# A change to a kernel

A Trainium2 kernel in Tile. Each change is traced through the code before it is run; then its result is given, and at the end why.

## The inputs

From the reference program:

~~~python
kernel_name = 'mk_xattn_ffn_d4_seqx_r8_f1ecb8'
~~~

The reference program's inputs, by name, type and shape:

~~~text
x: float32 [16, 64, 512]
ctx_4096: float32 [16, 64, 512]
L0_xattn_Wq: float32 [64, 64]
L0_xattn_bq: float32 [64]
L0_xattn_Wk: float32 [64, 64]
L0_xattn_bk: float32 [64]
L0_xattn_Wv: float32 [64, 64]
L0_xattn_bv: float32 [64]
L0_xattn_Wo: float32 [64, 64]
L0_xattn_bo: float32 [64]
L0_ffn_w_gate: float32 [256, 512]
L0_ffn_s_wgate: float32 [256]
L0_ffn_w_up: float32 [256, 512]
L0_ffn_s_wup: float32 [256]
L0_ffn_w_down: float32 [512, 256]
L0_ffn_s_wdown: float32 [512]
L0_ffn_inv_gate: float32 [512]
L0_ffn_inv_up: float32 [512]
L0_ffn_inv_inter: float32 [256]
L1_xattn_Wq: float32 [512, 4096]
L1_xattn_Wk: float32 [512, 1024]
L1_xattn_Wv: float32 [512, 1024]
L1_xattn_Wo: float32 [4096, 512]
L1_xattn_q_norm_w: float32 [128]
L1_xattn_k_norm_w: float32 [128]
L1_ffn_weight: float32 [512, 512]
L1_ffn_bias: float32 [512]
L2_xattn_Wq: float32 [512, 512]
L2_xattn_Wk: float32 [512, 128]
L2_xattn_Wv: float32 [512, 128]
L2_xattn_Wo: float32 [512, 512]
L2_ffn_A: float32 [64, 16, 512]
L2_ffn_B: float32 [64, 512, 16]
L2_ffn_Wr: float32 [64, 512]
L3_xattn_Wq: float32 [1536, 512]
L3_xattn_Wk: float32 [384, 512]
L3_xattn_Wv: float32 [384, 512]
L3_xattn_Wo: float32 [512, 1536]
L3_ffn_weight_q3: int32 [8192, 32]
L3_ffn_weight_ranges: float16 [8192, 2]
L3_ffn_bias: float16 [512]
~~~

## The kernel

This version passes the check below.

~~~python
from contextlib import ExitStack
import concourse.bass as bass
import concourse.tile as tile
from concourse import mybir
from concourse._compat import with_exitstack
from concourse.masks import make_identity
F32 = mybir.dt.float32
F16 = mybir.dt.float16
BF16 = mybir.dt.bfloat16
I32 = mybir.dt.int32
U32 = mybir.dt.uint32
AF = mybir.ActivationFunctionType
ALU = mybir.AluOpType
AX = mybir.AxisListType
P = 128
B, S, D = 16, 64, 512
NTOK = B * S
NT = NTOK // P
NC = D // P
LN_EPS = 1e-5
MAGIC = 12582912.0
LOWEST = -3.4e38
W_LEN = 5376
def bc(ap, axis, n):
    a = ap.unsqueeze(axis)
    shape = list(a.shape)
    shape[axis] = n
    return a.to_broadcast(shape)
def windows(ap, first, n_win, length):
    return bass.AP(
        tensor=ap.tensor,
        offset=ap.offset + first,
        ap=[list(ap.ap[0]), [1, n_win], [1, length]],
    )
PAGE = 2048
class Block:
    def __init__(self, ctx, tc):
        self.tc, self.nc = tc, tc.nc
        nc = self.nc
        self.ctx = ctx
        self.const = ctx.enter_context(tc.tile_pool(name="const", bufs=1))
        self.psum = ctx.enter_context(
            tc.tile_pool(name="psum", bufs=8, space=bass.MemoryType.PSUM)
        )
        self.ident = self.const.tile([P, P], F32, tag="ident", name="ident")
        make_identity(nc, self.ident)
        self.ident16 = self.const.tile([P, P], BF16, tag="ident16", name="ident16")
        nc.vector.tensor_copy(self.ident16, self.ident)
        self.mhalf = self.const.tile([P, 32], F32, tag="mhalf", name="mhalf")
        nc.gpsimd.memset(self.mhalf, -0.5)
        self.mmagic = self.const.tile([P, 1], F32, tag="mmagic", name="mmagic")
        nc.gpsimd.memset(self.mmagic, -MAGIC)
        self.x = [
            self.const.tile([P, D], F32, tag=f"x{t}", name=f"x{t}") for t in range(NT)
        ]
        self.kvT = self.const.tile([P, NC, NT, 4, S], F32, tag="kvT", name="kvT")
    def stream(self, c, t):
        return self.kvT[:, c, t, 1:3, :].rearrange("p b s -> p (b s)")
    def both(self, c, b):
        two = slice(2 * (b % 2), 2 * (b % 2) + 2)
        return self.kvT[:, c, b // 2, two, :].rearrange("p b s -> p (b s)")
    def context(self, c, b):
        return self.kvT[:, c, b // 2, 3 * (b % 2), :]
class Lane:
    def __init__(self, k, name, side, banks):
        self.k, self.tc, self.nc, self.name = k, k.tc, k.nc, name
        self.side, self.banks = side, banks
        self.small = self.pool(k.ctx, "small", 4)
    def pool(self, es, name, bufs=2):
        return es.enter_context(
            self.tc.tile_pool(
                name=f"{self.name}_{name}", bufs=bufs, side=self.side, reuse_waits="tile"
            )
        )
    def bank(self, shape, name, dtype=F32):
        return self.k.psum.tile(
            shape, dtype, tag=f"ps_{self.name}", bufs=self.banks, name=name
        )
    def pages(self, es):
        self.wpool = self.pool(es, "w", 4)
    def page(self, name, n):
        return self.wpool.tile([P, PAGE], F32, tag="w", name=name)[:, :n]
    def rsqrt(self, out, v):
        self.nc.gpsimd.tensor_tensor(out, v, self.k.mhalf[:, : v.shape[1]], ALU.pow)
    def layernorm(self, t, out):
        nc, x = self.nc, self.k.x[t]
        st = self.small.tile([P, 6], F32, tag="st", name="st")
        nc.vector.bn_stats(st, x)
        mv = self.small.tile([P, 2], F32, tag="mv", name="mv")
        nc.vector.bn_aggr(mv, st)
        rs = self.small.tile([P, 2], F32, tag="rs", name="rs")
        nc.vector.tensor_scalar_add(rs[:, 0:1], mv[:, 1:2], LN_EPS)
        self.rsqrt(rs[:, 1:2], rs[:, 0:1])
        nc.vector.tensor_scalar(out, x, mv[:, 0:1], rs[:, 1:2], ALU.subtract, ALU.mult)
    def transposed(self, src, n, name, dtype=F32):
        ps = self.bank([P, n, P], name, dtype)
        ident = self.k.ident if dtype == F32 else self.k.ident16
        for c in range(n):
            self.nc.tensor.transpose(ps[:, c, :], src[:, c * P : (c + 1) * P], ident)
        return ps
    def add_to(self, t, ps):
        self.nc.vector.tensor_tensor(self.k.x[t], self.k.x[t], ps, ALU.add)
class Normed:
    def __init__(self, ln, pool, tiles):
        self.ln, self.pool, self.tiles = ln, pool, tiles
        self.n_norm = self.n_tr = 0
        self.xn = {}
    def norm(self, t):
        xn = self.pool.tile([P, D], F32, tag="xn", name="xn", bufs=2)
        self.ln.layernorm(t, xn)
        self.xn[t] = xn
    def turn(self, t):
        ps = self.ln.transposed(self.xn.pop(t), NC, "ps_xT")
        self.ln.nc.scalar.copy(
            self.ln.k.kvT[:, :, t, 1:3, :].rearrange("p c b s -> p c (b s)"), ps
        )
    def need(self, i):
        n = len(self.tiles)
        while self.n_norm < min(i + 3, n) or self.n_tr < min(i + 2, n):
            if self.n_norm < n and self.n_norm < self.n_tr + 2:
                self.norm(self.tiles[self.n_norm])
                self.n_norm += 1
            else:
                self.turn(self.tiles[self.n_tr])
                self.n_tr += 1
class Need:
    def __init__(self, n, rate):
        self.n, self.rate = n, rate
def ticks(units, steps, gate=lambda unit: None):
    for n in range(len(units) + max(lag for lag, _, _ in steps)):
        if n < len(units):
            need = gate(units[n])
            if need is not None:
                yield need
        for lag, step, cost in steps:
            if 0 <= n - lag < len(units):
                step(units[n - lag])
                yield cost
class WindowAttention:
    WIN, LEFT, NH = 16, 8, 32
    NG = 4
    def __init__(self, es, ln, ctx_in, wt, bias):
        self.ln, self.ctx_in = ln, ctx_in
        k, nc = ln.k, ln.nc
        NH = self.NH
        pool = ln.pool(es, "l0c", 1)
        self.group = pool.tile([P, 2, NH], F32, tag="group", name="group")
        nc.gpsimd.memset(self.group, 0.0)
        self.spread = pool.tile([P, 2 * P], F32, tag="spread", name="spread")
        for i in range(2):
            nc.vector.tensor_reduce(
                self.group[:, i, 16 * i : 16 * (i + 1)],
                k.ident.rearrange("p (h d) -> p h d", d=8),
                AX.X,
                ALU.add,
            )
        for w in range(self.NG):
            rows = slice(w * NH, (w + 1) * NH)
            nc.vector.tensor_copy(
                self.spread[rows].rearrange("p (h d) -> p h d", d=8),
                bc(k.ident[rows, rows], 2, 8),
            )
        self.wbd = pool.tile([P, 4, P], F32, tag="wbd", name="wbd")
        nc.gpsimd.memset(self.wbd, 0.0)
        self.bcol = pool.tile([P, 4], F32, tag="bcol", name="bcol")
        for r in range(2):
            rows = slice(r * S, (r + 1) * S)
            nc.sync.dma_start(self.wbd[rows, :, rows], wt)
            nc.sync.dma_start(self.bcol[rows, :], bias)
    def run(self, tiles, n_sums):
        with ExitStack() as es:
            self.pool = self.ln.pool(es, "l0a", 1)
            yield from self.weights(tiles)
            for i, t in enumerate(tiles):
                yield from self.output(i, t, n_sums)
    def inputs(self, t):
        ln, nc, pool, LEFT = self.ln, self.ln.nc, self.pool, self.LEFT
        cn = pool.tile([P, D], F32, tag="cn", name="cn")
        nc.sync.dma_start(cn, self.ctx_in[t * P : (t + 1) * P, :])
        xn = pool.tile([P, D], F32, tag="xn", name="xn")
        ln.layernorm(t, xn)
        qs = pool.tile([P, D], F32, tag="qs", name="qs", bufs=2)
        kp = pool.tile([P, D + self.WIN], F32, tag="kp", name="kp", bufs=2)
        vp = pool.tile([P, D + self.WIN], F32, tag="vp", name="vp", bufs=2)
        for pad in (kp, vp):
            nc.gpsimd.memset(pad[:, :LEFT], 0.0)
            nc.gpsimd.memset(pad[:, LEFT + D :], 0.0)
        for j, (src, dst) in enumerate(
            ((xn, qs), (cn, kp[:, LEFT : LEFT + D]), (cn, vp[:, LEFT : LEFT + D]))
        ):
            ps = ln.bank([P, D], "ps_qkv")
            nc.tensor.matmul(ps, lhsT=self.wbd[:, j, :], rhs=src, start=True, stop=True)
            nc.scalar.activation(dst, ps, AF.Identity, bias=self.bcol[:, j : j + 1])
        return qs, kp, vp
    def products(self, name):
        return self.pool.tile([P, self.NG, D], F32, tag="prod", name=name, bufs=2)
    def weights(self, tiles):
        ln, nc, pool = self.ln, self.ln.nc, self.pool
        WIN, NH, NG = self.WIN, self.NH, self.NG
        self.kept = []
        for t in tiles:
            self.kept.append(self.inputs(t))
            yield 3.0
        dots = pool.tile([P, WIN // NG, D], F32, tag="dots", name="dots")
        for g in range(WIN // NG):
            ps = ln.bank([P, D], "ps_dot")
            for i, (qs, kp, _) in enumerate(self.kept):
                prod = self.products("prod")
                nc.vector.tensor_tensor(
                    prod, bc(qs, 1, NG), windows(kp, g * NG, NG, D), ALU.mult
                )
                for w in range(NG):
                    nc.tensor.matmul(
                        ps[w * NH : (w + 1) * NH],
                        lhsT=self.group[:, i, :],
                        rhs=prod[:, w, :],
                        start=i == 0,
                        stop=i == 1,
                    )
                yield 2.6
            nc.scalar.copy(dots[:, g, :], ps)
        self.att = pool.tile([P, WIN // NG, D], F32, tag="att", name="att")
        es_of = {}
        for c in range(NC + 1):
            if c < NC:
                ps = ln.bank([P, WIN, NH], "ps_dotT")
                for g in range(WIN // NG):
                    nc.tensor.transpose(
                        ps[:, g * NG : (g + 1) * NG, :].rearrange("p w h -> p (w h)"),
                        dots[:, g, c * P : (c + 1) * P],
                        ln.k.ident,
                    )
                e = pool.tile([P, WIN, NH], F32, tag="e", name="e", bufs=2)
                mx = ln.small.tile([P, NH], F32, tag="mx0", name="mx0")
                nc.vector.tensor_reduce(mx, ps.rearrange("p w h -> p h w"), AX.X, ALU.max)
                nc.vector.tensor_tensor(e, ps, bc(mx, 1, WIN), ALU.subtract)
                nc.scalar.activation(e, e, AF.Exp, scale=8.0**-0.5)
                sm = ln.small.tile([P, NH], F32, tag="sm0", name="sm0")
                nc.vector.tensor_reduce(sm, e.rearrange("p w h -> p h w"), AX.X, ALU.add)
                nc.vector.reciprocal(sm, sm)
                nc.gpsimd.tensor_tensor(e, e, bc(sm, 1, WIN), ALU.mult)
                es_of[c] = e
                yield 2.3
            if c > 0:
                ps = ln.transposed(
                    es_of[c - 1].rearrange("p w h -> p (w h)"), WIN // NG, "ps_att"
                )
                nc.scalar.copy(self.att[:, :, (c - 1) * P : c * P], ps)
                yield 0.5
    def output(self, i, t, n_sums):
        ln, nc = self.ln, self.ln.nc
        NH, NG = self.NH, self.NG
        n_groups = self.WIN // NG
        vp = self.kept[i][2]
        po = None
        sums = []
        def project(last):
            nonlocal po
            first = po is None
            if first:
                po = ln.bank([P, D], "ps_o")
            nc.tensor.matmul(
                po, lhsT=self.wbd[:, 3, :], rhs=sums.pop(0), start=first, stop=last
            )
        acc = None
        for g in range(n_groups):
            pv = self.products("pv")
            pss = []
            for w in range(NG):
                rows = slice(w * NH, (w + 1) * NH)
                ps = ln.bank([P, D], "ps_exp")
                nc.tensor.matmul(
                    ps,
                    lhsT=self.spread[rows, i * P : (i + 1) * P],
                    rhs=self.att[rows, g, :],
                    start=True,
                    stop=True,
                )
                pss.append(ps)
            for w, ps in enumerate(pss):
                o = g * NG + w
                nc.vector.tensor_tensor(pv[:, w, :], ps, vp[:, o : o + D], ALU.mult)
            nc.gpsimd.tensor_tensor(pv[:, 0:2, :], pv[:, 0:2, :], pv[:, 2:4, :], ALU.add)
            if g % (n_groups // n_sums) == 0:
                acc = self.pool.tile([P, D], F32, tag="acc", name="acc", bufs=2)
                nc.gpsimd.tensor_tensor(acc, pv[:, 0, :], pv[:, 1, :], ALU.add)
            else:
                nc.gpsimd.tensor_tensor(acc, acc, pv[:, 0, :], ALU.add)
                nc.gpsimd.tensor_tensor(acc, acc, pv[:, 1, :], ALU.add)
            yield 3.0
            if sums:
                project(False)
            if (g + 1) % (n_groups // n_sums) == 0:
                sums.append(acc)
        yield 2.0
        project(True)
        x = ln.k.x[t]
        nc.vector.scalar_tensor_tensor(x, po, self.bcol[:, 3:4], x, ALU.add, ALU.add)
class Int8Ffn:
    IN, H = 512, 256
    QMAX, LIMIT = 127.0, 10.0
    def __init__(self, es, ln, w_gu, w_down, rows):
        self.ln, nc = ln, ln.nc
        pool = ln.pool(es, "l0w", 1)
        w = pool.tile([P, 3072], F32, tag="w", name="w_l0f")
        self.wgu = w[:, 0:2048].rearrange("p (c j n) -> p c j n", c=NC, j=2)
        self.wd = w[:, 2048:3072].rearrange("p (c n) -> p c n", c=2)
        nc.sync.dma_start(w[:, 0:2048], w_gu)
        nc.sync.dma_start(w[:, 2048:3072], w_down)
        rv = pool.tile([P, sum(r.shape[0] for r in rows)], F32, tag="rv", name="rv")
        at = 0
        self.vec = []
        for r in rows:
            n = r.shape[0]
            nc.sync.dma_start(rv[:, at : at + n], r.partition_broadcast(P))
            self.vec.append(rv[:, at : at + n])
            at += n
    def run(self, tiles):
        with ExitStack() as es:
            yield from self.steps(tiles, self.ln.pool(es, "l0f"))
    def steps(self, tiles, pool):
        ln, k, nc = self.ln, self.ln.k, self.ln.nc
        IN, H, QMAX, LIMIT = self.IN, self.H, self.QMAX, self.LIMIT
        wgu, wd = self.wgu, self.wd
        inv_gate, inv_up, s_wgate, s_wup, inv_inter, s_wdown = self.vec
        normed = Normed(ln, pool, tiles)
        kept = {}
        def scaled(src, inv, n, tag, engine):
            xs = pool.tile([P, n], F32, tag=f"xs{tag}", name="xs")
            engine.tensor_tensor(xs, src, inv, ALU.mult)
            sc = ln.small.tile([P, 2], F32, tag=f"sc{tag}", name="sc", bufs=6)
            nc.vector.tensor_reduce(sc[:, 0:1], xs, AX.X, ALU.max, apply_absolute_value=True)
            nc.vector.tensor_scalar(
                sc[:, 0:1], sc[:, 0:1], 1.0 / QMAX, 1e-8, ALU.mult, ALU.max
            )
            nc.vector.reciprocal(sc[:, 1:2], sc[:, 0:1])
            nc.vector.tensor_scalar(xs, xs, sc[:, 1:2], MAGIC, ALU.mult, ALU.add)
            return xs, sc[:, 0:1]
        def integers(xs, n, tag):
            ps = ln.transposed(xs, n // P, "ps_q")
            qT = pool.tile([P, n // P, P], F32, tag=f"qT{tag}", name="qT")
            nc.scalar.activation(qT, ps, AF.Identity, bias=k.mmagic)
            nc.gpsimd.tensor_scalar(qT, qT, QMAX, -QMAX, ALU.min, ALU.max)
            return qT
        def norm(t):
            xb = pool.tile([P, IN], BF16, tag="xb", name="xb")
            ln.layernorm(t, xb)
            kept[t] = [
                scaled(xb, inv, IN, str(j), nc.gpsimd) for j, inv in enumerate((inv_gate, inv_up))
            ]
        def turn(t):
            kept[t] = [(integers(xs, IN, str(j)), sc) for j, (xs, sc) in enumerate(kept[t])]
        def hidden(t):
            out = []
            for j, sw in enumerate((s_wgate, s_wup)):
                qT, sc = kept[t][j]
                ps = ln.bank([P, H], "ps_gu")
                for c in range(NC):
                    nc.tensor.matmul(
                        ps,
                        lhsT=qT[:, c, :],
                        rhs=wgu[:, c, j, :],
                        start=c == 0,
                        stop=c == NC - 1,
                    )
                o = pool.tile([P, H], F32, tag=f"o{j}", name="o")
                nc.vector.scalar_tensor_tensor(o, ps, sc, sw, ALU.mult, ALU.mult)
                out.append(o)
            gate, up = out
            sg = pool.tile([P, H], F32, tag="sg", name="sg")
            nc.scalar.activation(sg, gate, AF.Exp, scale=-1.0)
            nc.vector.tensor_scalar_add(sg, sg, 1.0)
            nc.vector.reciprocal(sg, sg)
            nc.vector.tensor_tensor(gate, gate, sg, ALU.mult)
            nc.vector.tensor_tensor(gate, gate, up, ALU.mult)
            inter = pool.tile([P, H], BF16, tag="inter", name="inter")
            nc.vector.tensor_scalar(inter, gate, LIMIT, -LIMIT, ALU.min, ALU.max)
            kept[t] = scaled(inter, inv_inter, H, "i", nc.vector)
        def turn_hidden(t):
            xs, sc = kept[t]
            kept[t] = integers(xs, H, "i"), sc
        def down(t):
            qT, sc = kept.pop(t)
            ps = ln.bank([P, D], "ps_dn")
            for c in range(2):
                nc.tensor.matmul(
                    ps, lhsT=qT[:, c, :], rhs=wd[:, c, :], start=c == 0, stop=c == 1
                )
            y = pool.tile([P, D], F32, tag="y", name="y")
            nc.vector.scalar_tensor_tensor(y, ps, sc, s_wdown, ALU.mult, ALU.mult)
            nc.gpsimd.tensor_tensor(k.x[t], k.x[t], y, ALU.add)
        yield from ticks(
            tiles,
            [
                (0, norm, 5.0),
                (2, hidden, 4.0),
                (1, turn, 1.0),
                (6, normed.turn, 0.5),
                (4, down, 1.0),
                (3, turn_hidden, 0.5),
                (5, normed.norm, 1.5),
            ],
        )
class Attention:
    G = 4
    def __init__(self, ln, pool, hd):
        self.ln, self.nc, self.pool, self.hd = ln, ln.nc, pool, hd
        self.scale = hd**-0.5
    def weights(self, qT, kT):
        nc, ln = self.nc, self.ln
        ps = ln.bank([P, 4, P], "ps_s")
        for i in range(4):
            nc.tensor.matmul(
                ps[:, i, :],
                lhsT=qT[:, i // 2, 2 * (i % 2) : 2 * (i % 2) + 2, :].rearrange(
                    "p g s -> p (g s)"
                ),
                rhs=kT[:, i // 2, :],
                start=True,
                stop=True,
            )
        mx = ln.small.tile([P, 4], F32, tag="mx", name="mx")
        nc.vector.tensor_reduce(mx, ps, AX.X, ALU.max)
        nc.vector.tensor_scalar_mul(mx, mx, -self.scale)
        p = self.pool.tile([P, 4, P], F32, tag="p", name="p", bufs=2)
        sm = ln.small.tile([P, 4], F32, tag="sm", name="sm")
        for i in range(4):
            nc.scalar.activation(
                p[:, i, :],
                ps[:, i, :],
                AF.Exp,
                bias=mx[:, i : i + 1],
                scale=self.scale,
                accum_out=sm[:, i : i + 1],
            )
        nc.vector.reciprocal(sm, sm)
        nc.gpsimd.tensor_tensor(p, p, bc(sm, 2, P), ALU.mult)
        return p
    def turned(self, p):
        ps = self.ln.transposed(p.rearrange("p i n -> p (i n)"), 4, "ps_pT")
        pT = self.pool.tile([P, 2, 2 * P], F32, tag="pT", name="pT")
        self.nc.vector.tensor_copy(
            pT.rearrange("p b n -> p (b n)"), ps.rearrange("p i n -> p (i n)")
        )
        return pT
    def values(self, pT, v):
        ps = self.ln.bank([self.hd, 2, self.G, S], "ps_a")
        for j in range(2):
            self.nc.tensor.matmul(
                ps[:, j, :, :], lhsT=v[:, j, :], rhs=pT[:, j, :], start=True, stop=True
            )
        return ps
    def project(self, t, chunks, wo):
        ps = self.ln.bank([P, D], "ps_wo")
        for g, a in enumerate(chunks):
            self.nc.tensor.matmul(
                ps, lhsT=a, rhs=wo[:, g, :], start=g == 0, stop=g == len(chunks) - 1
            )
        self.ln.add_to(t, ps)
def normed_attention(ln, groups, rates, w_in, norms):
    k, nc = ln.k, ln.nc
    HD, NKV = 128, 8
    with ExitStack() as es:
        wpool = ln.pool(es, "l1w")
        pool = ln.pool(es, "l1a")
        at = Attention(ln, pool, HD)
        G = at.G
        nw = pool.tile([P, 2], F32, tag="nw", name="nw", bufs=1)
        nc.sync.dma_start(nw, norms)
        nqk = pool.tile([P, 1], F32, tag="nqk", name="nqk", bufs=1)
        nc.vector.tensor_tensor(nqk, nw[:, 0:1], nw[:, 1:2], ALU.mult)
        NQ, NKVW = NC * G * HD, NC * 2 * HD
        w_qkv, w_o, kept = {}, {}, {}
        def qkv_weights(n):
            if n < NKV * len(groups) and n not in w_qkv:
                w = wpool.tile([P, NQ + NKVW], F32, tag="qkv", name=f"l1a_w{n}")
                nc.sync.dma_start(w, w_in[n % NKV, :, : NQ + NKVW])
                w_qkv[n] = (
                    w[:, :NQ].rearrange("p (c n) -> p c n", c=NC),
                    w[:, NQ:].rearrange("p (c n) -> p c n", c=NC),
                )
        def out_weights(n):
            if n >= 0 and n not in w_o:
                w = wpool.tile([P, G * D], F32, tag="o", name=f"l1a_o{n}")
                nc.sync.dma_start(w, w_in[n % NKV, :, NQ + NKVW :])
                w_o[n] = w.rearrange("p (g n) -> p g n", g=G)
        qkv_weights(0)
        def keys_values(u):
            n, t = u
            if t == groups[n // NKV][0]:
                qkv_weights(n + 1)
                out_weights(n - 1)
            ps = ln.bank([P, 2, 2, HD], "ps_kv")
            for j in range(2):
                for c in range(NC):
                    nc.tensor.matmul(
                        ps[:, j, :, :],
                        lhsT=k.both(c, 2 * t + j),
                        rhs=w_qkv[n][1][:, c, :],
                        start=c == 0,
                        stop=c == NC - 1,
                    )
            sq = pool.tile([P, 6, HD], F32, tag="sq", name="sq", bufs=1)
            nc.scalar.activation(sq[:, 4:6, :], ps[:, :, 0, :], AF.Square)
            kn = pool.tile([P, 2, HD], F32, tag="kn", name="kn")
            nc.scalar.copy(kn, ps[:, :, 0, :])
            v = pool.tile([P, 2, HD], F32, tag="v", name="v", bufs=4)
            nc.scalar.copy(v, ps[:, :, 1, :])
            kept[u] = dict(v=v, sq=sq, kn=kn)
        def queries(u):
            n, t = u
            d = kept[u]
            ps = ln.bank([P, G, HD], "ps_q")
            for c in range(NC):
                nc.tensor.matmul(
                    ps,
                    lhsT=k.stream(c, t),
                    rhs=w_qkv[n][0][:, c, :],
                    start=c == 0,
                    stop=c == NC - 1,
                )
            sq, kn = d.pop("sq"), d["kn"]
            nc.scalar.activation(sq[:, 0:4, :], ps, AF.Square)
            qn = pool.tile([P, G, HD], F32, tag="qn", name="qn")
            nc.scalar.copy(qn, ps)
            r = ln.small.tile([P, 6], F32, tag="r", name="r")
            nc.vector.tensor_reduce(r, sq, AX.X, ALU.add)
            nc.vector.tensor_scalar(r, r, 1.0 / HD, 1e-6, ALU.mult, ALU.add)
            ln.rsqrt(r, r)
            nc.vector.tensor_tensor(qn, qn, bc(r[:, 0:4], 2, HD), ALU.mult)
            nc.vector.tensor_tensor(kn, kn, bc(r[:, 4:6], 2, HD), ALU.mult)
            d["qn"] = qn
        def turn(u):
            d = kept[u]
            ps = ln.transposed(d.pop("qn").rearrange("p g d -> p (g d)"), G, "ps_qT")
            qT = pool.tile([P, 2, G, S], F32, tag="qT", name="qT")
            nc.scalar.copy(
                qT.rearrange("p b g s -> p g b s"), ps.rearrange("p g (b s) -> p g b s", b=2)
            )
            ps = ln.transposed(d.pop("kn").rearrange("p b d -> p (b d)"), 2, "ps_kT")
            kT = pool.tile([P, 2, P], F32, tag="kT", name="kT")
            nc.scalar.mul(kT, ps, nqk)
            d.update(qT=qT, kT=kT)
        def scores(u):
            d = kept[u]
            d["p"] = at.weights(d.pop("qT"), d.pop("kT"))
        def turn_weights(u):
            d = kept[u]
            d["pT"] = at.turned(d.pop("p"))
        def values(u):
            d = kept[u]
            ps = at.values(d.pop("pT"), d.pop("v"))
            aT = pool.tile([P, G, 2, S], F32, tag="aT", name="aT")
            nc.scalar.copy(aT.rearrange("p g b s -> p b g s"), ps)
            d["aT"] = aT
        def project(u):
            n, t = u
            out_weights(n)
            aT = kept.pop(u)["aT"]
            at.project(t, [aT[:, g].rearrange("p b s -> p (b s)") for g in range(G)], w_o[n])
        needs = {(NKV * i, ts[0]): Need(i, rates[i]) for i, ts in enumerate(groups)}
        yield from ticks(
            [(NKV * i + h, t) for i, ts in enumerate(groups) for h in range(NKV) for t in ts],
            [
                (0, keys_values, 3.4),
                (2, scores, 0.9),
                (0, queries, 3.4),
                (3, turn_weights, 0.4),
                (4, project, 3.4),
                (3, values, 0.9),
                (1, turn, 0.7),
            ],
            lambda u: needs.pop(u, None),
        )
def mxfp4_ffn(ln, tiles, w_in, bias):
    k, nc = ln.k, ln.nc
    BLK = 32
    NB = D // BLK
    w = ln.page("w_l1f", 2048)
    nc.sync.dma_start(w, w_in)
    wn = w.rearrange("p (t n) -> p t n", t=NC)
    with ExitStack() as es:
        pool = ln.pool(es, "l1f")
        bf = pool.tile([P, D], F32, tag="bf", name="bf", bufs=1)
        nc.sync.dma_start(bf, bias.partition_broadcast(P))
        def binade(out, src):
            nc.vector.tensor_single_scalar(
                out.bitcast(U32), src.bitcast(U32), 0x7F800000, ALU.bitwise_and
            )
        def quantised(src):
            am = ln.small.tile([P, NB], F32, tag="am", name="am")
            x3 = src.rearrange("p (n i) -> p n i", i=BLK)
            nc.vector.tensor_reduce(am, x3, AX.X, ALU.max, apply_absolute_value=True)
            top = ln.small.tile([P, NB], F32, tag="top", name="top")
            binade(top, am)
            lim = ln.small.tile([P, 3, NB], F32, tag="lim", name="lim")
            for i, f in enumerate((0.25, 1.5, -1.5)):
                nc.vector.tensor_scalar_mul(lim[:, i, :], top, f)
            m = pool.tile([P, D], F32, tag="m", name="m")
            binade(m, src)
            m3 = m.rearrange("p (n i) -> p n i", i=BLK)
            nc.vector.tensor_tensor(m3, m3, bc(lim[:, 0, :], 2, BLK), ALU.max)
            u = pool.tile([P, D], F32, tag="u", name="u")
            nc.vector.scalar_tensor_tensor(u, m, MAGIC / 2, src, ALU.mult, ALU.add)
            nc.vector.scalar_tensor_tensor(u, m, -MAGIC / 2, u, ALU.mult, ALU.add)
            u3 = u.rearrange("p (n i) -> p n i", i=BLK)
            nc.vector.tensor_tensor(u3, u3, bc(lim[:, 2, :], 2, BLK), ALU.max)
            q = pool.tile([P, D], BF16, tag="q", name="q")
            nc.vector.tensor_tensor(
                q.rearrange("p (n i) -> p n i", i=BLK), u3, bc(lim[:, 1, :], 2, BLK), ALU.min
            )
            return q
        wT = pool.tile([P, NC, D], BF16, tag="wT", name="wT", bufs=1)
        kept = {}
        def quantise(u):
            kind, i = u
            if kind == "w":
                kept[u] = quantised(wn[:, i, :])
            else:
                xn = pool.tile([P, D], F32, tag="xn", name="xn")
                ln.layernorm(i, xn)
                kept[u] = quantised(xn)
                nc.gpsimd.tensor_tensor(k.x[i], k.x[i], bf, ALU.add)
        def turn(u):
            kind, i = u
            ps = ln.transposed(kept.pop(u), NC, "ps_mx", BF16)
            if kind == "w":
                nc.scalar.copy(wT[:, :, i * P : (i + 1) * P], ps)
            else:
                xT = pool.tile([P, NC, P], BF16, tag="xT", name="xT")
                nc.scalar.copy(xT, ps)
                kept[u] = xT
        def product(u):
            kind, i = u
            if kind == "w":
                return
            xT = kept.pop(u)
            ps = ln.bank([P, D], "ps_o")
            for c in range(NC):
                nc.tensor.matmul(
                    ps, lhsT=xT[:, c, :], rhs=wT[:, c, :], start=c == 0, stop=c == NC - 1
                )
            ln.add_to(i, ps)
        units = [("w", i) for i in range(NC)] + [("x", t) for t in tiles]
        yield from ticks(units, [(0, quantise, 8.0), (2, product, 0.9), (1, turn, 0.3)])
def small_head_attention(ln, tiles, w_in):
    k, nc = ln.k, ln.nc
    HD, R, NP = 16, 4, 4
    NTL = len(tiles)
    t0 = tiles[0]
    wkv, wq, wo = ln.page("w_l2k", 1024), ln.page("w_l2q", 2048), ln.page("w_l2o", 2048)
    nc.sync.dma_start(wkv, w_in[:, 2048:3072])
    nc.sync.dma_start(wq, w_in[:, 0:2048])
    nc.sync.dma_start(wo, w_in[:, 3072:5120])
    wk = wkv[:, 0:512].rearrange("p (c n) -> p c n", c=NC)
    wv = wkv[:, 512:1024].rearrange("p (c n) -> p c n", c=NC)
    wq = wq.rearrange("p (c n) -> p c n", c=NC)
    wo = wo.rearrange("p (c n) -> p c n", c=NC)
    with ExitStack() as es:
        pool = ln.pool(es, "l2a")
        odd = pool.tile([P, 2], F32, tag="odd", name="odd", bufs=1)
        nc.vector.tensor_reduce(
            odd, k.ident.rearrange("p (i j d) -> p j i d", j=2, d=HD), AX.XY, ALU.add
        )
        normed = Normed(ln, pool, tiles)
        kbd = pool.tile([P, 2 * NTL, 2, S], F32, tag="kbd", name="kbd", bufs=1)
        for i in range(0, NTL, 4):
            ps = ln.bank([P, 8, S], "ps_k")
            for c in range(NC):
                nc.tensor.matmul(
                    ps,
                    lhsT=wk[:, c, :],
                    rhs=k.kvT[:, c, t0 + i : t0 + i + 4, 0:4:3, :],
                    start=c == 0,
                    stop=c == NC - 1,
                )
            for j in range(2):
                nc.scalar.mul(kbd[:, 2 * i : 2 * i + 8, j, :], ps, odd[:, j : j + 1])
            yield 3.4
        vbd = pool.tile([P, 2 * NTL, NP, 2, HD], F32, tag="vbd", name="vbd", bufs=1)
        nc.gpsimd.memset(vbd, 0.0)
        for i in range(0, NTL, 2):
            ps = ln.bank([P, 4, NP, 2, HD], "ps_v")
            for b in range(4):
                for c in range(NC):
                    for j in range(2):
                        nc.tensor.matmul(
                            ps[j * S : (j + 1) * S, b],
                            lhsT=k.context(c, 2 * (t0 + i) + b),
                            rhs=wv[:, c, :],
                            start=c == 0,
                            stop=c == NC - 1,
                        )
            for j in range(2):
                rows = slice(j * S, (j + 1) * S)
                nc.vector.tensor_copy(
                    vbd[rows, 2 * i : 2 * i + 4, :, j, :], ps[rows, :, :, j, :]
                )
            yield 3.4
        for i in range(NTL):
            normed.need(i)
            yield 0.5
        qT = pool.tile([P, R, 2 * NTL, S], F32, tag="qT", name="qT", bufs=1)
        for i in range(0, NTL, 4):
            for r in range(R):
                ps = ln.bank([P, 8, S], "ps_q")
                for c in range(NC):
                    nc.tensor.matmul(
                        ps,
                        lhsT=wq[:, c, r * P : (r + 1) * P],
                        rhs=k.kvT[:, c, t0 + i : t0 + i + 4, 1:3, :],
                        start=c == 0,
                        stop=c == NC - 1,
                    )
                nc.scalar.copy(qT[:, r, 2 * i : 2 * i + 8, :], ps)
                yield 3.4
        kept = {}
        def scores(n):
            pss = [ln.bank([P, R * 2, S], "ps_s") for _ in range(NP)]
            for r in range(R):
                for i, ps in enumerate(pss):
                    rows = slice(2 * HD * i, 2 * HD * (i + 1))
                    for m in range(2):
                        nc.tensor.matmul(
                            ps[m * S : (m + 1) * S, 2 * r : 2 * r + 2, :],
                            lhsT=qT[rows, r, 2 * n + m, :],
                            rhs=kbd[rows, 2 * n + m],
                            start=True,
                            stop=True,
                        )
            kept[n] = []
            for ps in pss:
                mx = ln.small.tile([P, R * 2], F32, tag="mx2", name="mx2")
                nc.vector.tensor_reduce(mx, ps, AX.X, ALU.max)
                p = pool.tile([P, R * 2, S], F32, tag="p", name="p", bufs=6)
                nc.vector.tensor_tensor(p, ps, bc(mx, 2, S), ALU.subtract)
                nc.scalar.activation(p, p, AF.Exp, scale=HD**-0.5)
                sm = ln.small.tile([P, R * 2], F32, tag="sm2", name="sm2")
                nc.vector.tensor_reduce(sm, p, AX.X, ALU.add)
                nc.vector.reciprocal(sm, sm)
                nc.gpsimd.tensor_tensor(p, p, bc(sm, 2, S), ALU.mult)
                kept[n].append(p)
        def turn(n):
            pT = pool.tile([P, NP, R, P], F32, tag="pT", name="pT", bufs=1)
            for i, p in enumerate(kept[n]):
                ps = ln.transposed(p.rearrange("p h s -> p (h s)"), R, "ps_pT")
                nc.scalar.copy(pT[:, i], ps)
            kept[n] = pT
        def values(n):
            pT = kept[n]
            pa = ln.bank([P, R, P], "ps_a")
            for m in range(2):
                for i in range(NP):
                    nc.tensor.matmul(
                        pa[2 * HD * i : 2 * HD * (i + 1), :, m * S : (m + 1) * S],
                        lhsT=vbd[:, 2 * n + m, i].rearrange("p j d -> p (j d)"),
                        rhs=pT[:, i, :, m * S : (m + 1) * S],
                        start=True,
                        stop=True,
                    )
            aT = pool.tile([P, R, P], F32, tag="aT", name="aT")
            nc.scalar.copy(aT, pa)
            kept[n] = aT
        def project(n):
            aT = kept.pop(n)
            ps = ln.bank([P, D], "ps_wo")
            for r in range(R):
                nc.tensor.matmul(
                    ps, lhsT=aT[:, r, :], rhs=wo[:, r, :], start=r == 0, stop=r == R - 1
                )
            ln.add_to(t0 + n, ps)
        yield from ticks(
            range(NTL),
            [(1, turn, 2.0), (2, project, 3.4), (1, values, 1.0), (0, scores, 3.0)],
        )
def lora_experts(ln, tiles, w_a, w_r, w_b):
    k, nc = ln.k, ln.nc
    KE, R = 64, 16
    KR = KE * R
    SCALING = 2.0
    wa, wb = [], []
    for ws, src in ((wa, w_a), (wb, w_b)):
        for i in range(2):
            ws.append(ln.page("w_l2f", PAGE))
            nc.sync.dma_start(ws[i], src[:, i * PAGE : (i + 1) * PAGE])
    wa = [w[:, c * KR : (c + 1) * KR] for w in wa for c in range(2)]
    wb = [w[:, j * D : (j + 1) * D] for w in wb for j in range(4)]
    with ExitStack() as es:
        pool = ln.pool(es, "l2f")
        wr = pool.tile([P, NC, KE], F32, tag="wr", name="wr", bufs=1)
        nc.sync.dma_start(wr.rearrange("p c n -> p (c n)"), w_r)
        normed = Normed(ln, pool, tiles)
        normed.need(-1)
        kept = {}
        def router(t):
            normed.need(tiles.index(t))
            ps = ln.bank([P, KE], "ps_r")
            for c in range(NC):
                nc.tensor.matmul(
                    ps, lhsT=k.stream(c, t), rhs=wr[:, c, :], start=c == 0, stop=c == NC - 1
                )
            sc = pool.tile([P, KE], F32, tag="sc", name="sc")
            nc.scalar.copy(sc, ps)
            left = sc
            best = []
            for i in range(2):
                m8 = ln.small.tile([P, 8], F32, tag=f"m8{i}", name="m8")
                nc.vector.max(m8, left)
                nxt = pool.tile([P, KE], F32, tag=f"left{i}", name="left")
                nc.vector.match_replace(nxt, m8, left, LOWEST)
                left = nxt
                best.append(m8)
            gate = pool.tile([P, KE], F32, tag="gate", name="gate")
            nc.vector.tensor_tensor(gate, left, sc, ALU.not_equal)
            sm = ln.small.tile([P, 2], F32, tag="smr", name="smr")
            nc.vector.tensor_scalar_mul(sm[:, 0:1], best[0][:, 0:1], -1.0)
            nc.scalar.activation(sc, sc, AF.Exp, bias=sm[:, 0:1])
            nc.vector.tensor_tensor(gate, gate, sc, ALU.mult)
            nc.vector.tensor_reduce(sm[:, 1:2], gate, AX.X, ALU.add)
            nc.vector.reciprocal(sm[:, 1:2], sm[:, 1:2])
            nc.vector.tensor_scalar_mul(gate, gate, sm[:, 1:2])
            kept[t] = gate
        def hidden(t):
            gate = kept[t]
            hg = pool.tile([P, KE, R], F32, tag="hg", name="hg")
            for i in range(2):
                ps = ln.bank([P, KE // 2, R], "ps_h")
                for c in range(NC):
                    nc.tensor.matmul(
                        ps,
                        lhsT=k.stream(c, t),
                        rhs=wa[c][:, i * 512 : (i + 1) * 512],
                        start=c == 0,
                        stop=c == NC - 1,
                    )
                part = slice(i * KE // 2, (i + 1) * KE // 2)
                nc.vector.tensor_tensor(
                    hg[:, part, :], ps, bc(gate[:, part], 2, R), ALU.mult
                )
            kept[t] = hg
        def turn(t):
            flat = kept[t].rearrange("p k r -> p (k r)")
            hT = pool.tile([P, KR // P, P], F32, tag="hT", name="hT")
            for i in range(2):
                ps = ln.transposed(flat[:, i * 512 : (i + 1) * 512], 4, "ps_hT")
                nc.scalar.copy(hT[:, 4 * i : 4 * i + 4, :], ps)
            kept[t] = hT
        def output(t):
            hT = kept.pop(t)
            ps = ln.bank([P, D], "ps_o")
            for j in range(KR // P):
                nc.tensor.matmul(
                    ps, lhsT=hT[:, j, :], rhs=wb[j], start=j == 0, stop=j == KR // P - 1
                )
            nc.vector.scalar_tensor_tensor(k.x[t], ps, SCALING, k.x[t], ALU.mult, ALU.add)
        yield from ticks(
            tiles,
            [(0, router, 0.9), (2, output, 6.9), (0, hidden, 6.9), (1, turn, 0.9)],
        )
def packed_attention(ln, tiles, w_in, w_v):
    k, nc = ln.k, ln.nc
    HD, NKV = 96, 4
    with ExitStack() as es:
        pool = ln.pool(es, "l3a")
        at = Attention(ln, pool, HD)
        G = at.G
        NJ = G * HD // P
        R = P - HD
        wv = ln.page("l3a_wv", NC * NKV * HD)
        nc.sync.dma_start(wv, w_v)
        wv = wv.rearrange("p (c n) -> p c n", c=NC)
        normed = Normed(ln, pool, tiles)
        normed.need(-1)
        nb = 2 * len(tiles)
        v_all = pool.tile([P, nb, NKV * HD], F32, tag="v_all", name="v_all", bufs=1)
        for i, t in enumerate(tiles):
            normed.need(i)
            for j in range(2):
                ps = ln.bank([P, NKV * HD], "ps_v")
                for c in range(NC):
                    nc.tensor.matmul(
                        ps,
                        lhsT=k.both(c, 2 * t + j),
                        rhs=wv[:, c, :],
                        start=c == 0,
                        stop=c == NC - 1,
                    )
                nc.scalar.copy(v_all[:, 2 * i + j, :], ps)
                yield 2.6
        heads, kept = {}, {}
        def head_weights(h):
            if h < NKV and h not in heads:
                n_q, n_k = NC * G * HD, NC * HD
                n = n_q + n_k
                wa, wb = ln.page(f"l3a_w{h}", n), ln.page(f"l3a_o{h}", NJ * D)
                nc.sync.dma_start(wa, w_in[h, :, :n])
                nc.sync.dma_start(wb, w_in[h, :, n:])
                heads[h] = (
                    wa[:, :n_q].rearrange("p (c n) -> p c n", c=NC),
                    wa[:, n_q:n].rearrange("p (c n) -> p c n", c=NC),
                    wb.rearrange("p (g n) -> p g n", g=NJ),
                )
        def keys(u):
            h, t = u
            if t == tiles[0]:
                head_weights(h)
                head_weights(h + 1)
            wk = heads[h][1]
            ps = ln.bank([HD, 4, P], "ps_k")
            for c in range(NC):
                nc.tensor.matmul(
                    ps, lhsT=wk[:, c, :], rhs=k.kvT[:, c, t : t + 2], start=c == 0, stop=c == NC - 1
                )
            kT = pool.tile([HD, 4, P], F32, tag="kT", name="kT")
            nc.scalar.copy(kT, ps)
            kept[u] = dict(kT=kT)
        def queries(u):
            h, t = u
            wq = heads[h][0]
            qT = pool.tile([HD, 4, G, S], F32, tag="qT", name="qT")
            for j0, n in ((0, 2), (2, 1)):
                ps = ln.bank([P, n, 4, S], "ps_q")
                for j in range(n):
                    for c in range(NC):
                        nc.tensor.matmul(
                            ps[:, j],
                            lhsT=wq[:, c, (j0 + j) * P : (j0 + j + 1) * P],
                            rhs=k.kvT[:, c, t : t + 2, 1:3, :],
                            start=c == 0,
                            stop=c == NC - 1,
                        )
                nc.vector.tensor_copy(
                    qT[:, :, j0 : j0 + n, :].rearrange("p b j s -> p j b s"), ps[:HD]
                )
                for j in range(n):
                    r = R * (j0 + j)
                    nc.scalar.copy(qT[r : r + R, :, NJ, :], ps[HD:, j])
            kept[u]["qT"] = qT
        def scores(u):
            d = kept[u]
            qT, kT = d.pop("qT"), d.pop("kT")
            d["p"] = [
                at.weights(qT[:, 2 * i : 2 * i + 2], kT[:, 2 * i : 2 * i + 2]) for i in range(2)
            ]
        def turn_weights(u):
            d = kept[u]
            d["pT"] = [at.turned(p) for p in d.pop("p")]
        def values(u):
            h, t = u
            d = kept[u]
            aP = pool.tile([P, NJ, 4, S], F32, tag="aP", name="aP")
            for i, pT in enumerate(d.pop("pT")):
                b = 2 * (tiles.index(t) + i)
                ps = at.values(pT, v_all[:, b : b + 2, h * HD : (h + 1) * HD])
                two = slice(2 * i, 2 * i + 2)
                nc.scalar.copy(
                    aP[:HD, :, two, :].rearrange("p g b s -> p b g s"), ps[:, :, :NJ, :]
                )
                for j in range(NJ):
                    nc.scalar.copy(aP[HD:, j, two, :], ps[R * j : R * (j + 1), :, NJ, :])
            d["aP"] = aP
        def project(u):
            h, t = u
            aP = kept.pop(u)["aP"]
            for i in range(2):
                chunks = [
                    aP[:, j, 2 * i : 2 * i + 2, :].rearrange("p b s -> p (b s)")
                    for j in range(NJ)
                ]
                at.project(t + i, chunks, heads[h][2])
        yield from ticks(
            [(h, t) for h in range(NKV) for t in tiles[::2]],
            [
                (0, keys, 3.4),
                (1, scores, 1.8),
                (0, queries, 5.2),
                (2, turn_weights, 0.9),
                (3, project, 5.2),
                (2, values, 1.7),
            ],
        )
def q3_ffn(ln, tiles, w_q, w_ranges, bias, out):
    k, nc = ln.k, ln.nc
    GRP = 32
    NGR = D // GRP
    q3 = ln.page("w_l3f", 2048).bitcast(I32)
    nc.sync.dma_start(q3, w_q)
    with ExitStack() as es:
        pool = ln.pool(es, "l3f")
        wf = pool.tile([P, NC * D], F32, tag="wf", name="wf", bufs=1)
        r16 = pool.tile([P, NC * NGR, 2], F16, tag="r16", name="r16", bufs=1)
        nc.sync.dma_start(r16, w_ranges)
        b16 = pool.tile([P, D], F16, tag="b16", name="b16", bufs=1)
        nc.sync.dma_start(b16, bias.partition_broadcast(P))
        bf = pool.tile([P, D], F32, tag="bf", name="bf", bufs=1)
        nc.vector.tensor_copy(bf, b16)
        r = pool.tile([P, 2, NC * NGR], F32, tag="r", name="r", bufs=1)
        nc.vector.tensor_copy(r, r16.rearrange("p n j -> p j n"))
        nc.vector.tensor_tensor(r[:, 1, :], r[:, 1, :], r[:, 0, :], ALU.subtract)
        wT = pool.tile([P, NC, D], F32, tag="wT", name="wT", bufs=1)
        kept = {}
        def values(u):
            kind, i = u
            if kind == "w":
                part = wf[:, i * D : (i + 1) * D]
                nc.vector.tensor_scalar_mul(part, q3[:, i * D : (i + 1) * D], 1.0 / 7.0)
                w3 = part.rearrange("p (n i) -> p n i", i=GRP)
                groups = slice(i * NGR, (i + 1) * NGR)
                nc.vector.tensor_tensor(w3, w3, bc(r[:, 1, groups], 2, GRP), ALU.mult)
                nc.vector.tensor_tensor(w3, w3, bc(r[:, 0, groups], 2, GRP), ALU.add)
                kept[u] = part
            else:
                xn = pool.tile([P, D], F32, tag="xn", name="xn")
                ln.layernorm(i, xn)
                nc.gpsimd.tensor_tensor(k.x[i], k.x[i], bf, ALU.add)
                kept[u] = xn
        def turn(u):
            kind, i = u
            ps = ln.transposed(kept.pop(u), NC, "ps_xT")
            if kind == "w":
                nc.scalar.copy(wT[:, :, i * P : (i + 1) * P], ps)
            else:
                xT = pool.tile([P, NC, P], F32, tag="xT", name="xT")
                nc.scalar.copy(xT, ps)
                kept[u] = xT
        def product(u):
            kind, i = u
            if kind == "w":
                return
            xT = kept.pop(u)
            ps = ln.bank([P, D], "ps_o")
            for c in range(NC):
                nc.tensor.matmul(
                    ps, lhsT=xT[:, c, :], rhs=wT[:, c, :], start=c == 0, stop=c == NC - 1
                )
            ln.add_to(i, ps)
            nc.sync.dma_start(out[i * P : (i + 1) * P, :], k.x[i])
        units = [("w", i) for i in range(NC)] + [("x", t) for t in tiles]
        yield from ticks(units, [(0, values, 2.0), (2, product, 3.4), (1, turn, 0.5)])
def merged(main, side):
    marks = 0
    rate = 1.0
    owed = 0.0
    def advance():
        nonlocal marks
        cost = next(side, None)
        if cost is MARK:
            marks += 1
            return 0.0
        return cost
    for cost in main:
        if isinstance(cost, Need):
            while marks <= cost.n:
                advance()
            owed, rate = 0.0, cost.rate
            continue
        owed += rate * cost
        while owed > 0:
            cost = advance()
            if cost is None:
                owed = 0.0
                break
            owed -= cost
MARK = object()
@with_exitstack
def decoder_kernel(ctx: ExitStack, tc: tile.TileContext, i: dict, out: bass.AP):
    nc = tc.nc
    k = Block(ctx, tc)
    a, b = Lane(k, "a", "left", 4), Lane(k, "b", "right", 4)
    groups = [[2 * n, 2 * n + 1] for n in range(NT // 2)]
    halves = [list(range(NT // 2)), list(range(NT // 2, NT))]
    def first_layers(ln):
        with ExitStack() as es:
            attention = WindowAttention(es, ln, i["ctx"], i["l0a_w"], i["l0a_b"])
            for t in range(NT):
                nc.sync.dma_start(k.x[t], i["x"][t * P : (t + 1) * P, :])
            ffn = Int8Ffn(
                es,
                ln,
                i["l0f_gu"],
                i["l0f_down"],
                [i[f"l0f_{n}"] for n in ("ig", "iu", "sg", "su", "ii", "sd")],
            )
            for c in range(NC):
                for r in range(2):
                    nc.sync.dma_start(k.kvT[:, c, :, 3 * r, :], i["ctxT"][c, :, :, r, :])
            for n, tiles in enumerate(groups):
                yield from attention.run(tiles, 4 if n == 0 else 1)
                yield from ffn.run(tiles)
                yield MARK
    def last_layers(ln, tiles):
        yield from small_head_attention(ln, tiles, i["l2a_w"])
        yield from lora_experts(ln, tiles, i["l2f_a"], i["l2f_r"], i["l2f_b"])
        yield from packed_attention(ln, tiles, i["l3a_w"], i["l3a_v"])
        yield from q3_ffn(ln, tiles, i["l3f_q"], i["l3f_r"], i["l3f_b"], out)
    def side():
        yield from first_layers(b)
        b.pages(ctx)
        yield from mxfp4_ffn(b, halves[0], i["l1f_w"], i["l1f_b"])
        yield MARK
        yield from last_layers(b, halves[0])
    def main():
        yield from normed_attention(a, groups, [0.5, 0.5, 0.5, 0.4], i["l1a_w"], i["l1a_n"])
        yield Need(len(groups), 1.0)
        a.pages(ctx)
        yield from mxfp4_ffn(a, halves[1], i["l1f_w"], i["l1f_b"])
        yield from last_layers(a, halves[1])
    with tc.manual_schedule(engines={mybir.EngineType.PE}):
        other = side()
        merged(main(), other)
        for _ in other:
            pass
def laid_out(a):
    import numpy as np
    def chunks(w):
        return w.reshape(-1, P, w.shape[1]).transpose(1, 0, 2).reshape(P, -1)
    a = {n: np.asarray(v) for n, v in a.items()}
    i = {"x": a["x"].reshape(NTOK, D), "ctx": a["ctx_4096"].reshape(NTOK, D)}
    i["ctxT"] = i["ctx"].T.reshape(NC, P, NT, 2, S)
    i["l0a_w"] = np.stack([a[f"L0_xattn_W{n}"].T for n in "qkvo"], 1)
    i["l0a_b"] = np.stack([a[f"L0_xattn_b{n}"] for n in "qkvo"], 1)
    i["l0f_gu"] = chunks(np.concatenate([a["L0_ffn_w_gate"].T, a["L0_ffn_w_up"].T], 1))
    i["l0f_down"] = chunks(a["L0_ffn_w_down"].T)
    for n, m in zip(
        ("ig", "iu", "ii", "sg", "su", "sd"),
        ("inv_gate", "inv_up", "inv_inter", "s_wgate", "s_wup", "s_wdown"),
    ):
        i[f"l0f_{n}"] = a[f"L0_ffn_{m}"]
    def per_head(wq, wk, wv, wo, hd, n_kv):
        rows = []
        order = np.arange(4 * hd)
        if hd < P:
            order = [
                np.r_[j * hd : (j + 1) * hd, 3 * hd + (P - hd) * j : 3 * hd + (P - hd) * (j + 1)]
                for j in range(3)
            ]
            order = np.concatenate(order)
        for h in range(n_kv):
            q = chunks(wq[:, 4 * h * hd : 4 * (h + 1) * hd][:, order])
            kv = [w[:, h * hd : (h + 1) * hd] for w in (wk, wv) if w is not None]
            o = chunks(wo[4 * h * hd : 4 * (h + 1) * hd][order])
            rows.append(np.concatenate([q, chunks(np.concatenate(kv, 1)), o], 1))
        return np.stack(rows)
    w = [a[f"L1_xattn_W{n}"] for n in "qkvo"]
    i["l1a_w"] = per_head(*w, 128, 8)
    i["l1a_n"] = np.stack([a["L1_xattn_q_norm_w"], a["L1_xattn_k_norm_w"]], 1)
    i["l1f_w"] = chunks(a["L1_ffn_weight"])
    i["l1f_b"] = a["L1_ffn_bias"]
    order = np.arange(D).reshape(8, 4, 16).transpose(1, 0, 2).reshape(-1)
    w = [a[f"L2_xattn_W{n}"] for n in "qkvo"]
    w = [w[0][:, order], w[1], w[2], w[3][order]]
    i["l2a_w"] = np.concatenate([chunks(m) for m in w], 1)
    i["l2f_a"] = chunks(a["L2_ffn_A"].reshape(-1, D).T)
    i["l2f_r"] = chunks(a["L2_ffn_Wr"].T)
    i["l2f_b"] = chunks(a["L2_ffn_B"].transpose(0, 2, 1).reshape(-1, D))
    w = [a[f"L3_xattn_W{n}"].T for n in "qkvo"]
    i["l3a_w"] = per_head(w[0], w[1], None, w[3], 96, 4)
    i["l3a_v"] = chunks(w[2])
    i["l3f_q"] = chunks(a["L3_ffn_weight_q3"].reshape(D, D))
    i["l3f_r"] = chunks(a["L3_ffn_weight_ranges"].reshape(D, -1)).reshape(P, -1, 2)
    i["l3f_b"] = a["L3_ffn_bias"]
    return {n: np.ascontiguousarray(v) for n, v in i.items()}
def kernel(**inputs):
    import concourse.bacc as bacc
    from concourse.bass_utils import run_bass_kernel_spmd
    nc = bacc.Bacc("TRN2", target_bir_lowering=False, num_devices=1)
    arrays, args = {}, {}
    for name, a in laid_out(inputs).items():
        arrays[f"in_{name}"] = a
        args[name] = nc.dram_tensor(
            f"in_{name}", a.shape, mybir.dt.from_np(a.dtype), kind="ExternalInput"
        ).ap()
    out = nc.dram_tensor("out_x", (NTOK, D), F32, kind="ExternalOutput").ap()
    with tile.TileContext(nc) as tc:
        decoder_kernel(tc, args, out)
    r = run_bass_kernel_spmd(nc, [arrays], core_ids=[0])
    return r.results[0]["out_x"].reshape(B, S, D)
~~~

## The check

Each version is built for the chip and then run in the instruction-level simulator with its race detector on. The run must end, and the outputs must be finite and agree with the reference within bounds. A version can fail by a data race, a semaphore race, a deadlock, NaN or inf, wrong values, a read of memory that it has not written, or a refusal by the build. The simulator fills memory that was never written with NaN and refuses most reads of bytes that still belong to an earlier tile. Tile gives a tile its slot at its first write; tiles of one tag take their slots in the order in which the code first writes them, while other ready work may be reordered; a deadlock over slots is found when the kernel is built. The race detector takes semaphore waits and drains, with what follows from them, as order. Queue order serves between TensorE's matmuls and transposes, except in the row-tile case below; on another engine it does not order a compute instruction's write after an earlier compute instruction's read, whatever the distance. It also counts as data races, when nothing orders them, two engines on one PSUM bank and 32-partition quadrant, reads included; two matmuls from different row tiles of one tiling mode into one bank and quadrant; and two Pool instructions in which different Q7 cores both read or both write the same 16 partitions, the cores being counted from each operand's start partition. A wait on an engine's compute instruction covers its earlier compute instructions. Most reads of SBUF or PSUM bytes last written under another tensor's name are refused, padding included.

## Change 1, to the kernel above

~~~diff
--- before.py
+++ after.py
@@ -1105,7 +1105,7 @@
         a.pages(ctx)
         yield from mxfp4_ffn(a, halves[1], i["l1f_w"], i["l1f_b"])
         yield from last_layers(a, halves[1])
-    with tc.manual_schedule(engines={mybir.EngineType.PE}):
+    with tc.manual_schedule(engines={mybir.EngineType.PE, mybir.EngineType.DVE, mybir.EngineType.Activation, mybir.EngineType.Pool}):
         other = side()
         merged(main(), other)
         for _ in other:
~~~

### Trace

1. The diff has one hunk. `tc.manual_schedule(engines={mybir.EngineType.PE})` now also names DVE, Activation and Pool. No buffer, shape, tag, `bufs` value or index changes. SP, which issues the DMAs, stays unlisted. What changes is the freedom to issue other ready work first on three engines: each must now follow the order of the code, as PE already does.

2. Plain data dependencies point backwards in code order, so they cannot form a cycle. Slots can: a new tile of a tag may be written in code before the last reader of the tile whose slot it takes. So the question for each tag is whether its `bufs` covers the tiles live in code order.

3. `WindowAttention.output`, lane b, 4 banks. At g=2 `po` holds one bank and three `ps_exp` take the rest. The fourth matmul needs the first bank back, through the DVE multiply of w=0. That multiply comes later in code but on another queue, and it needs only matmul 0 and a `pv` slot that Pool has finished with. It closes. `acc` has 2 slots: `project` pops acc0 at g=1, before acc2 is written at g=2. `e` has 2 slots: e0 is read at c=1, before e2.

4. `Int8Ffn` handles two tiles per run with 2 slots for its per-unit tags, so the third-tile case never arises.

5. `normed_attention`: `v` is written at tick n and read at n+3, with 4 slots. `kn` and `qn` live one tick with 2. `p` is one tile per unit, written by `scores` at n+2 and read by `turn_weights` at n+3 after the next unit's `p`: 2 tiles, 2 slots. `aT` lives from n+3 to n+4. All fit.

6. `mxfp4_ffn`: `q` has two live tiles and 2 slots; `xT` is consumed before the next is turned. `small_head_attention`: `turn` (lag 1) precedes `scores` (lag 0), so four `p` tiles are read before four more are written; 6 slots suffice. `lora_experts`: `hg` has two live, `hT` is used before the next `turn`. These close.

7. `packed_attention` has the steps `(0, keys)`, `(1, scores)`, `(0, queries)`, `(2, turn_weights)`, `(3, project)`, `(2, values)`. `scores` calls `at.weights` twice per unit, and each call allocates `p = self.pool.tile([P, 4, P], F32, tag="p", name="p", bufs=2)`. Tick 1: unit 0 writes p0 and p1, filling both slots. Tick 2: `scores` of unit 1 comes first and must write p2. The slot of p0 comes free only after the PE transposes in `turn_weights` of unit 0, which stand later in tick 2. Can PE reach them?

8. PE order at tick 2: `keys(2)`, two `ps_s` banks for `scores(1)`, two `ps_q` banks for `queries(2)` (`for j0, n in ((0, 2), (2, 1))`), then the `ps_pT` bank of `turned`. The lane has 4 banks. `ps_k` is returned by the Activation copy in `keys`, ahead of the exponentials. Then ps_s0, ps_s1, ps_q0 and ps_q1 occupy all four, and `ps_pT` needs one back.

9. Who returns one? ps_s0 and ps_s1 are read by `nc.scalar.activation(p[:, i, :], ps[:, i, :], ...)`, whose first instance is the first write of p2 and waits for p0. ps_q0 and ps_q1 are read by DVE and by `nc.scalar.copy(qT[r : r + R, :, NJ, :], ps[HD:, j])`. Those copies stand behind the exponentials on Activation, which now keeps code order. So no bank is returned.

10. The cycle is: p2's exponential waits for the transposes of p0; the transposes wait for a bank; every bank waits for Activation work at or behind that exponential. With Activation and DVE unlisted, the `ps_q` copies could go first, since `qT` has 2 slots and unit 0's was read by `scores(0)` at tick 1. That freed a bank and broke the cycle. With 4 heads and two units each, tick 2 is certainly reached in both lanes.

11. Other places: the page slot for `l3a_o2` waits for queries of head 1, but its DMA is on unlisted SP, and w2 is requested before it. No new operand or unwritten read appears. The cycle of steps 8 to 10 depends on no timing, and slot cycles are found at build, so a deadlock while building is the expected first failure.

Verdict before the run: it deadlocks (chance of passing: 4 in 100).

### Result

The version deadlocked.

~~~text
DeadlockException: Deadlock detected!
Tile w_l2f_9678 (needed by I-9679, InstDMACopy from kernel.py::785) is waiting for a slot of tag 'w' of pool 'a_w' (bufs=4); all of that tag's slots are held by w_l2f_9672, w_l2f_9674, w_l2f_9676, w_l2o_8709.
Tile l3a_o2_9252 (needed by I-9254, InstDMACopy from kernel.py::897) is waiting for a slot of tag 'w' of pool 'b_w' (bufs=4); all of that tag's slots are held by l3a_o0_8941, l3a_o1_8945, l3a_w1_8944, l3a_w2_9251.
Tile p_9353 (needed by I-9355, InstActivation from kernel.py::428) is waiting for a slot of tag 'p' (without tag= or offset=, a tile's tag is its name) of pool 'b_l3a' (bufs=2); all of that tag's slots are held by p_9104, p_9120.
Tile ps_wo_9422 (needed by I-9423, InstMatmult from kernel.py::768) is waiting for a slot of tag 'ps_a' of pool 'psum' (bufs=4); all of that tag's slots are held by ps_pT_9398, ps_pT_9404, ps_pT_9410, ps_pT_9416.
If the tiles on a line above must be live at the same time, raise bufs= for their tag or give some of them another tag.
  line 1174, in kernel: with tile.TileContext(nc) as tc:
~~~

## Trying a fix

Step 7 found the fault: p_9353 of b_l3a waits for p_9104 and p_9120. The ring closes through lane a: ps_wo_9422 stops PE before their transposes, and its four ps_pT banks await Activation copies behind p_9353's exponential. turn_weights must precede scores, without more space.

~~~diff
--- before.py
+++ after.py
@@ -973,7 +973,7 @@
             [
                 (0, keys, 3.4),
+                (2, turn_weights, 0.9),
                 (1, scores, 1.8),
                 (0, queries, 5.2),
-                (2, turn_weights, 0.9),
                 (3, project, 5.2),
                 (2, values, 1.7),
~~~

Both old p tiles are now transposed before two more are written, so 2 slots suffice in either lane. The two pT tiles still reach values in the same tick, and SBUF space is unchanged. The other tags recount as backward waits; the ps_exp overlap closes through its own DVE multiply. The l3a_o2 load waits for queries of head 1 but its use is several ticks later. The remaining risk is a cross-lane wait missed in this count. Chance of passing: 88 in 100.

The patched version passed the check.

The run confirms that the new step order ends the deadlock with all four engines still listed; the patched version was not run on a chip. The patch cures the fault. By the count of live `p` tiles, the old step order with four slots would also serve, if SBUF has room. Given up is the issue of the next unit's score matmuls ahead of the earlier unit's transposes.

## Why change 1 failed

An engine listed in `manual_schedule` keeps one code order over both lanes, so an instruction that waits for a slot holds back everything behind it, the other lane's work included. Slot waits are safe there if, for each of them, the slot's last reader stands earlier in code, or can be reached without passing the waiting instruction.

Before the change Activation was unlisted. Ready copies out of PSUM could pass a stalled exponential, give a bank back and let PE go on to the transposes, although `scores` stood ahead of `turn_weights` with two `p` slots.

On a chip. The build stops while the instructions are being ordered, so no program exists and nothing reaches a chip.

The trace in hindsight. Step 7 decided it: two `p` slots, with `scores` ahead of `turn_weights`. Step 10, "the transposes wait for a bank", is false for this stall: PE stood at a lane a matmul that waited for a `ps_a` bank, and no `ps_b` wait is listed. Step 11 rightly expects a deadlock while building, but the cycle of steps 8 to 10, on which it rests this, was not the one met. Step 8's count of four banks in lane b recounts correctly but was not the block met. Step 6 examined lane a's tags singly and missed its four `ps_pT` banks behind the shared Activation order. Step 11 holds that l3a_o2 waits while w2 already has a page; the patched version left the page tags as they were and passed, so that wait was a consequence, as was that of w_l2f_9678.

To carry over. When more engines are pinned to code order, check each tag of which a tile is written before the last reader of the tile whose slot it takes. Follow the wait through every pinned queue and, where two lanes are interleaved, through the other lane's PSUM banks too.
